# A change to a kernel

A Trainium2 kernel in raw Bass. Each change is traced through the code before it is run; then its result is given, and at the end why.

## The inputs

From the reference program:

~~~python
kernel_name = 'mk_adaln_ffn_d1_seqx_r2_9d275b'
~~~

The reference program's inputs, by name, type and shape:

~~~text
x: float32 [16, 512, 512]
fside_16xSxS_0: float32 [16, 512, 512]
cond_64: float32 [16, 64]
mask_BxS_bk0: bool [16, 512]
L0_cond_g_in: float32 [512]
L0_cond_null_attn_bias: float32 [16]
L0_cond_Wq: float32 [512, 1024]
L0_cond_Wkv: float32 [512, 128]
L0_cond_Wo: float32 [1024, 512]
L0_cond_g_out: float32 [512]
L0_ffn_norm_weight: float32 [512]
L0_ffn_router_weight: float32 [16, 512]
L0_ffn_router_bias: float32 [16]
L0_ffn_fc1_weight: float32 [16, 2048, 512]
L0_ffn_fc1_bias: float32 [16, 2048]
L0_ffn_fc2_weight: float32 [16, 512, 2048]
L0_ffn_fc2_bias: float32 [16, 512]
~~~

## The kernel

This version passes the check below. Parts that the changes do not touch are left out, as marked.

~~~python
from contextlib import ExitStack
import concourse.bass as bass
import concourse.mybir as mybir
from concourse.alu_op_type import AluOpType as ALU
F32 = mybir.dt.float32
F32R = mybir.dt.float32r
BF16 = mybir.dt.bfloat16
I32 = mybir.dt.int32
U32 = mybir.dt.uint32
U8 = mybir.dt.uint8
I16 = mybir.dt.int16
U16 = mybir.dt.uint16
ACT = mybir.ActivationFunctionType
AX_X = mybir.AxisListType.X
P = 128
B, S, D = 16, 512, 512
H, DH = 16, 64
E, F = 16, 2048
N = B * S
NT = N // P
# ... lines 21 to 23 left out
CAP = N // E
CT = CAP // P
FT = F // P
# ... lines 27 to 35 left out
EP = E + 2
# ... lines 37 to 53 left out
    def __init__(self, eng, sem, base=0):
        self.eng, self.sem, self.base, self.n = eng, sem, base, 0
# ... lines 56 to 67 left out
def alone(eng, passed):
    eng.sem_inc(passed, 1)
def make_lists(nc, ctx, io, keep):
    with ExitStack() as scope:
        def sb(name, shape, dt=F32):
            return scope.enter_context(nc.sbuf_tensor("lists_" + name, shape, dt))
        def sem(name):
            return ctx.enter_context(nc.semaphore("lists_" + name))
# ... lines 76 to 92 left out
        begin = sb("begin", [P, NT])
# ... lines 94 to 104 left out
        with nc.Block() as block:
            @block.sync
            def _(sp):
                sp.dma_start(mask8[:, :], io["mask"].to_broadcast([P, N])).then_inc(mask_in, 16)
# ... lines 109 to 111 left out
                sp.dma_start(keep["null_k"][:, :], io["null_k"].to_broadcast([P, DH])).then_inc(const_in, 16)
                for name in ("g_out", "norm_w"):
                    sp.dma_start(keep[name][:, :], io[name].to_broadcast([P, D])).then_inc(const_in, 16)
                sp.dma_start(keep["null_bias"][:, :], io["null_bias"].to_broadcast([P, H])).then_inc(const_in, 16)
                sp.dma_start(keep["router_b"][:, :], io["router_b"].to_broadcast([P, E])).then_inc(const_in, 16)
                sp.dma_start(keep["router_wT"][:, :, :], io["router_wT"]).then_inc(const_in, 16)
                for group in keep["signals"].values():
                    for signal in group:
                        sp.sem_inc(signal, 1)
# ... lines 121 to 223 left out
def attend(nc, ctx, io, keep):
    with ExitStack() as scope:
# ... lines 226 to 229 left out
        def sem(name):
            return signals[name][0]
# ... lines 232 to 268 left out
        bank = [scope.enter_context(nc.psum_tensor(f"attend_bank{n}", [P, 512], F32)) for n in range(8)]
# ... lines 270 to 330 left out
        with nc.Block() as block:
# ... lines 332 to 639 left out
            def _(dve):
# ... lines 641 to 689 left out
                def highest(n, c):
                    g = slice(c * GH, (c + 1) * GH)
# ... lines 692 to 709 left out
                def probs_part(n, c):
                    g = slice(c * GH, (c + 1) * GH)
# ... lines 712 to 731 left out
                def scale_new(n, b):
                    g = slice(b * 4, (b + 1) * 4)
# ... lines 734 to 737 left out
                def out_parts(n, b):
                    g = slice(b * 4, (b + 1) * 4)
# ... lines 740 to 761 left out
                nc.vector.tensor_copy(flat(state[:, 0, :, :]), null_col[:, :].to_broadcast([P, KO * P])).then_inc(begun, 1)
# ... lines 763 to 767 left out
                def logits_elsewhere(n):
                    done(dve, logits_kept, n)
                    spare = bias[:, 0:NT * E // P, :].rearrange("p h j -> p (h j)").rearrange("p (t e) -> p t e", e=E)
                    nc.vector.tensor_tensor(spare, keep["logits"][:, NONE, :].unsqueeze(1).to_broadcast([P, NT, E]),
# ... lines 772 to 843 left out
            def _(pe):
# ... lines 845 to 861 left out
                def queries(n, a):
                    done(pe, qx_done, n)
                    cols = slice(a * 512, (a + 1) * 512)
# ... lines 865 to 881 left out
                def products(n, b):
# ... lines 883 to 885 left out
                    for t in range(2):
                        place = slice(DH - t * DH, 3 * DH - t * DH)
                        heads = slice(8 * b + t, 8 * b + 8, 2)
# ... lines 889 to 895 left out
                def project(n):
                    if isinstance(n, int) and n == 0:
# ... lines 898 to 1068 left out
def route_and_experts(nc, ctx, io, keep):
    HALF = CAP // 2
    Q = FT // 2
    G = E * Q
    A11, A12, A22, S1, S2, S3, S4 = range(7)
    B11, B22, B21, T1, T3, T2, T4 = range(7)
    RAW_B12, RAW_B11, RAW_B22, RAW_B21 = range(4)
# ... lines 1076 to 1083 left out
    LA, LB = 32, CAP // 32
    WHOLE = 1.5 * 2 ** 23
    SOURCE, WEIGHT, TOKEN = range(3)
    with ExitStack() as scope:
# ... lines 1088 to 1090 left out
        def sem(name):
            return ctx.enter_context(nc.semaphore("experts_" + name))
# ... lines 1093 to 1109 left out
        x_raw = sb("x_raw", [P, 4, 2, HALF])
# ... lines 1111 to 1114 left out
        pos_b = sb("pos_b", [P, EP, NT], BF16)
        ids_a = sb("ids_a", [P, LA], BF16)
        ids_b = sb("ids_b", [P, LB], BF16)
# ... lines 1118 to 1121 left out
        named = sb("named", [P, NT, 3, LB], BF16)
        list_i = sb("list_i", [LA, LB // CT, 3, CT], I32)
        name_f = sb("name_f", [LA, LB])
        ahead = sb("ahead", [P, 3, CT], U32)
# ... lines 1126 to 1135 left out
        b_a, b_b, b_c = bank("b_a"), bank("b_b"), bank("b_c")
        b_y = [bank(f"b_y{c}") for c in range(CT)]
        b_turn = bank("b_turn")
        halves = [t[:, :, :].rearrange("p a b -> p (a b)")[:, n * W:(n + 1) * W] for t in (rows, y) for n in range(2)]
        halves += [x_raw[:, :, :, :].rearrange("p a k t -> p (a k t)")[:, n * W:(n + 1) * W] for n in range(2)]
# ... lines 1141 to 1162 left out
        share = sb("share", [P, 1])
        same_r, same_h, ident_r = [h_lo[:, 0, 0, n * P:(n + 1) * P] for n in range(3)]
        same_i, same, before = p1_copy[:, 0:P].bitcast(I32), p1_copy[:, P:2 * P], p5_copy[:, 0:P]
        tile_id = sb("tile_id", [P, NT])
# ... lines 1167 to 1173 stand in the diff
        iota_ready, same_int, same_ready, before_ready = (
            sem("iota_ready"), sem("same_int"), sem("same_ready"), sem("before_ready"))
        counted_d, counted_a, summed = sem("counted_d"), sem("counted_a"), sem("summed")
        limit_ready, next_limit_ready, met_ready = sem("limit_ready"), sem("next_limit_ready"), sem("met_ready")
# ... lines 1178 to 1185 stand in the diff
        first_rows = [sem(f"first_rows{c}") for c in range(CT)]
        by_row = keep["logits"][:, 0:NT, :].rearrange("p (l j) e -> p j l e", j=J)
        lg_by_row = lg.rearrange("p (j l e) -> p j l e", l=L, e=E)
        high = key.bitcast(I16).rearrange("p (w two) -> p w two", two=2)[:, :, 1]
# ... lines 1190 to 1205 left out
        hot_step, hot_ready, list_summed, name_ready, list_ready, list_moved = (
            sem("hot_step"), sem("hot_ready"), sem("list_summed"), sem("name_ready"), sem("list_ready"),
# ... lines 1208 to 1213 left out
        def side_of(tensor, side, blocks):
            return tensor[:, bass.ds(side, 1), blocks, :, :].rearrange("p o b k t -> p (o b k t)")
        with nc.Block() as block:
            @block.sync
            def _(sp):
# ... lines 1219 to 1225 left out
                def load_b2(e):
                    sp.wait_ge(y_based, CT + e * CT)
                    sp.dma_start(b2[:, :], io["b2"][bass.ds(e, 1), :].to_broadcast([P, D])).then_inc(b2_in, 16)
# ... lines 1229 to 1237 left out
                sp.wait_ge(meta_ready, 2)
                sp.wait_ge(x_turned, KD)
                for n in range(L):
                    sp.dma_start(keep["meta_dram"].rearrange("(p t) c -> p t c", t=NT)[:, n * J:(n + 1) * J, :],
                                 gate[:, :, :].rearrange("p (j l) c -> p l j c", l=L)[:, n, :, :]).then_inc(meta_out, 16)
# ... lines 1243 to 1246 left out
                with sp.Fori(0, E - 1) as e:
                    for q in range(1, Q + 1):
                        if q == 4:
                            load_b2(e)
                        sp.wait_ge(w1_lo_done, 2 * (e * Q + q + 2))
                        load_w1(e * Q + (q + 3), (q + 1) % 2)
                        sp.wait_ge(w2_lo_done, e * Q + q + 1)
                        load_w2(e * Q + (q + 2), q % 2)
                last = E - 1
                for q in range(1, Q):
                    if q == 4:
                        load_b2(last)
                    g = last * Q + q
# ... lines 1260 to 1266 left out
            def _(pool):
                def weight_sums(turn, g, slot):
                    pool.wait_ge(w1_in[slot], (turn + 1) * 16)
                    if not (isinstance(g, int) and g < 2):
                        pool.wait_ge(w1_lo_done, (g - 1) * 2)
                    alone(pool, passed)
                    a21, a11, a12, a22 = [w1_raw[:, slot, n, :] for n in range(4)]
                    s1, s2, s3, s4 = [s_raw[:, slot, n, :] for n in range(4)]
                    nc.gpsimd.tensor_tensor(s1, a21, a22, ALU.add).then_inc(s_done, 1)
                    nc.gpsimd.tensor_tensor(s3, a11, a21, ALU.subtract).then_inc(s_done, 1)
                    pool.wait_ge(s_done, g * 4 + 1)
                    nc.gpsimd.tensor_tensor(s2, s1, a11, ALU.subtract).then_inc(s_done, 1)
                    pool.wait_ge(s_done, g * 4 + 3)
                    nc.gpsimd.tensor_tensor(s4, a12, s2, ALU.subtract).then_inc(s_done, 1)
                def move_list(n):
                    pool.wait_ge(list_ready, 3 * (n + 1))
                    alone(pool, passed)
                    pool.dma_start(ahead[:, :, :].rearrange("p f c -> p (f c)"),
                                   list_i[:, :, :, :].rearrange("a q f c -> a (q f c)").bitcast(U32)).then_inc(list_moved, 16)
                def fetch_meta(n):
                    pool.wait_ge(list_moved, (n + 1) * 16)
                    alone(pool, passed)
                    if isinstance(n, int) and n == 0:
                        pool.wait_ge(meta_out, 16 * L)
# ... lines 1291 to 1293 left out
                    for c in range(CT):
                        pool.indirect_dma_start(rows_meta[:, c, :], None, keep["meta_dram"],
                                                bass.IndirectOffsetOnAxis(ahead[:, WEIGHT, c:c + 1], 0)).then_inc(meta_in, 16)
                def fetch_rows(n):
                    pool.wait_ge(list_moved, (n + 1) * 16)
                    alone(pool, passed)
                    first = isinstance(n, int) and n == 0
                    if not first:
                        pool.wait_ge(x_turned, n * KD)
                        alone(pool, passed)
                    for c in range(CT):
                        pool.indirect_dma_start(rows[:, c, :], None, keep["xn_dram"],
                                                bass.IndirectOffsetOnAxis(ahead[:, SOURCE, c:c + 1], 0))\
                            .then_inc(first_rows[c] if first else rows_in, 16)
                def keep_ids(n):
                    nc.gpsimd.tensor_copy(next_ids[:, :], ahead[:, TOKEN, :]).then_inc(next_ready, 1)
                def adopt(n):
                    pool.wait_ge(next_ready, 2 * (n + 1))
                    alone(pool, passed)
                    nc.gpsimd.tensor_copy(ids[:, :], next_ids[:, :]).then_inc(ids_ready, 1)
                    nc.gpsimd.tensor_copy(weight[:, :], next_weight[:, :]).then_inc(weight_ready, 1)
                    pool.wait_ge(weight_ready, n + 1)
                    pool.wait_ge(ids_ready, n + 1)
                    alone(pool, passed)
# ... lines 1318 to 1334 left out
                pool.iota(ids_b[:, :], [[2, LB]], base=1 - LB, channel_multiplier=0,
                          allow_small_or_imprecise_dtypes=True).then_inc(iota_ready, 1)
                pool.memset(pos_a[:, E:EP, :], -1.0).then_inc(iota_ready, 1)
                pool.memset(pos_b[:, E:EP, :], 0.0).then_inc(iota_ready, 1)
# ... lines 1339 to 1341 left out
                weight_sums(0, 0, 0)
                weight_sums(0, 1, 1)
                for a in range(2):
                    half = slice(a * NT // 2, (a + 1) * NT // 2)
                    pool.wait_ge(first_hot, a + 1)
                    alone(pool, passed)
                    nc.gpsimd.tensor_tensor(named[:, half, 1, :], hot_b[:, half, :],
                                            from_ids[:, half].unsqueeze(2).to_broadcast([P, NT // 2, LB]),
                                            ALU.mult).then_inc(first_from, 1)
# ... lines 1351 to 1364 stand in the diff
                    for q in range(3, Q + 2):
                        weight_sums(e * (Q // 2) + (q + 2) // 2, e * Q + (q + 2), q % 2)
                        if q == 7:
                            move_list(e + 2)
                        elif q == 8:
                            fetch_meta(e + 2)
                    add_rows(e)
                    weight_sums(e * (Q // 2) + (Q + 4) // 2, e * Q + (Q + 4), 0)
                    pool.wait_ge(y_added, (e + 1) * CT * 16)
                    adopt(e + 1)
                for q in range(3, Q - 2):
                    weight_sums((E - 1) * (Q // 2) + (q + 2) // 2, (E - 1) * Q + q + 2, q % 2)
# ... lines 1377 to 1380 left out
            def _(act):
                def split_w1_raw(turn, slot):
                    act.wait_ge(w1_in[slot], (turn + 1) * 16)
                    nc.scalar.activation(w1_hi[:, slot, 0:3, :], w1_raw[:, slot, 1:4, :], ACT.Copy).then_inc(w1_hi_done, 1)
                def split_w1_sums(g, slot):
                    act.wait_ge(s_done, (g + 1) * 4)
                    nc.scalar.activation(w1_hi[:, slot, 3:7, :], s_raw[:, slot, :, :], ACT.Copy)\
                        .then_inc(w1_hi_done, 1)
                def x_copy(n, k, source):
                    first = RAW_B12 if k < 2 else RAW_B22
                    act.wait_ge(x_turned, n * KD + k + 1)
                    nc.scalar.activation(x_raw[:, first:first + 2, k % 2, :],
                                         source[:, :].rearrange("p (b t) -> p b t", t=HALF), ACT.Copy)\
                        .then_inc(x_raw_ready, 1)
                def split_x_raw(n, side):
                    act.wait_ge(x_raw_ready, n * KD)
                    alone(act, passed)
                    nc.scalar.activation(side_of(x_hi, side, slice(B11, T1)),
                                         x_raw[:, RAW_B11:, :, :].rearrange("p b k t -> p (b k t)"), ACT.Copy)\
                        .then_inc(x_hi_ready, 1)
                def split_x_sums(n, side):
                    act.wait_ge(t_ready, (n + 1) * 8)
                    alone(act, passed)
                    nc.scalar.activation(side_of(x_hi, side, slice(T1, T4 + 1)),
# ... lines 1405 to 1412 left out
                def first_split(out, source):
                    nc.scalar.activation(side_of(x_hi, 0, slice(out, out + 1)), source, ACT.Copy).then_inc(first_hi, 1)
                def first_sum_split(out, ready):
                    act.wait_ge(t_ready, ready)
                    first_split(out, y[:, out - T1, :])
                def first_raw(out, source):
                    nc.scalar.activation(x_raw[:, out, :, :].rearrange("p k t -> p (k t)"), source, ACT.Copy)\
                        .then_inc(first_raw_ready, 1)
                def period(e, q, g, turn, ahead=True, begin=(), middle=(), end=()):
                    slot = q % 2
                    act.wait_ge(product_done, g * 7 + 1)
                    nc.scalar.activation(p1_copy[:, :], b_a[:, 0:HALF], ACT.Copy).then_inc(copy_done, 1)
                    for extra in begin:
                        extra()
                    act.wait_ge(product_done, 3 if isinstance(g, int) and g == 0 else g * 7 + 2)
                    nc.scalar.activation(p5_copy[:, :], b_b[:, 0:HALF], ACT.Copy).then_inc(copy_done, 1)
                    if ahead:
                        split_w1_raw(turn + (1 if q % 2 else 0), 1 - slot)
                        split_w1_sums(g + 1, 1 - slot)
                    act.wait_ge(product_done, g * 7 + 4)
                    nc.scalar.activation(u2_copy[:, :], b_a[:, 0:HALF], ACT.Copy).then_inc(copy_done, 1)
                    for extra in middle:
                        extra()
                    act.wait_ge(w2_in[slot], (turn + 1) * 16)
                    if not (isinstance(g, int) and g == 0):
                        act.wait_ge(fc2_done, g)
                    nc.scalar.activation(w2_hi[:, slot, :], w2_raw[:, slot, :], ACT.Copy).then_inc(w2_hi_done, 1)
                    if q == 0:
                        act.wait_ge(b1_ready, e + 1)
                    act.wait_ge(sum_done, g * 3 + 2)
                    nc.scalar.activation(h[:, 0, :], h[:, 0, :], ACT.Gelu,
                                         bias=b1_now[:, 2 * q:2 * q + 1]).then_inc(gelu_done, 1)
                    act.wait_ge(gelu_done, g * 3 + 1)
                    nc.scalar.activation(h_hi[:, slot, 0, :], h[:, 0, :], ACT.Copy).then_inc(h_hi_done, 1)
                    act.wait_ge(sum_done, g * 3 + 3)
                    nc.scalar.activation(h[:, 1, HALF:CAP], h[:, 1, HALF:CAP], ACT.Gelu,
                                         bias=b1_now[:, 2 * q + 1:2 * q + 2]).then_inc(gelu_done, 1)
                    act.wait_ge(product_done, g * 7 + 7)
                    nc.scalar.activation(h[:, 1, 0:HALF], b_a[:, 0:HALF], ACT.Gelu,
                                         bias=b1_now[:, 2 * q + 1:2 * q + 2]).then_inc(gelu_done, 1)
                    act.wait_ge(gelu_done, g * 3 + 3)
                    nc.scalar.activation(h_hi[:, slot, 1, :], h[:, 1, :], ACT.Copy).then_inc(h_hi_done, 1)
                    for extra in end:
                        extra()
# ... lines 1457 to 1460 left out
                for n in range(ROUNDS):
                    act.wait_ge(limit_ready, n + 1)
                    for k, cols, out in ((1, slice(0, W), slice(0, W)), (3, slice(CUT, W), slice(W, 2 * W - CUT))):
# ... lines 1464 to 1467 left out
                    elif n == 6:
                        act.wait_ge(shifted, 4)
                        nc.scalar.activation(gate[:, :, :], gate[:, :, :], ACT.Exp).then_inc(exp_ready, 1)
                    elif n == 8:
# ... lines 1472 to 1477 stand in the diff
                    nc.scalar.activation(named[:, half, 2, :], hot_b[:, half, :], ACT.Copy, scale=part_id[:, 0:1])\
                        .then_inc(first_part, 1)
                act.wait_ge(b1_in, 16)
                nc.scalar.activation(warm[:, :], b1[:, 0, 0:1], ACT.Gelu).then_inc(passed, 1)
                adopt_b1(0)
                act.wait_ge(x_turned, 1)
                first_raw(RAW_B11, b_b11[:, :])
                first_split(B11, b_b11[:, :])
                act.wait_ge(x_turned, 2)
                first_split(B21, b_b21[:, :])
                act.wait_ge(x_turned, 3)
                first_raw(RAW_B12, b_b12[:, :])
                act.wait_ge(x_turned, 4)
# ... lines 1491 to 1497 stand in the diff
                        middle, end = (), ()
                        if q == 4:
                            middle = (lambda: x_copy(e + 1, 0, b_c),)
                            end = (lambda: x_copy(e + 1, 1, b_turn),)
                        elif q == 5:
                            middle = (lambda: x_copy(e + 1, 2, b_c),)
                            end = (lambda: x_copy(e + 1, 3, b_turn),)
                        elif q == 6:
                            middle = (lambda: split_x_raw(e + 1, side),)
                            end = (lambda: split_x_sums(e + 1, side),)
                        elif q == Q - 1:
                            end = (lambda: adopt_b1(e + 1),)
                        period(e, q, e * Q + q, e * (Q // 2) + q // 2, middle=middle, end=end)
                    period(e + 1, 0, e * Q + Q, e * (Q // 2) + Q // 2,
                           end=tuple(lambda c=c: scale_row(e, c) for c in range(CT)))
                for q in range(1, Q):
                    g = (E - 1) * Q + q
                    period(E - 1, q, g, g // 2, ahead=q < Q - 1)
# ... lines 1516 to 1518 left out
            def _(dve):
                def split_w1(g, slot, part):
                    dve.wait_ge(w1_hi_done, g * 2 + part + 1)
                    of, source = ((slice(0, 3), w1_raw[:, slot, 1:4, :]), (slice(3, 7), s_raw[:, slot, :, :]))[part]
                    nc.vector.tensor_tensor(w1_lo[:, slot, of, :], source, f32(w1_hi[:, slot, of, :]), ALU.subtract)\
                        .then_inc(w1_lo_done, 1)
                def digit(of, n, tiles, times):
                    return of[:, bass.ds(n, 1), tiles].rearrange("p o t -> p t o")\
                        .to_broadcast([P, tiles.stop - tiles.start, times])
# ... lines 1528 to 1542 stand in the diff
                                                    ALU.mult).then_inc(hot_step, 1)
                    else:
                        dve.wait_ge(hot_step, (n - 1) * 4 + 4)
                        nc.vector.tensor_scalar(named[:, :, 2, :], named[:, :, 2, :], part_id[:, :], None,
                                                ALU.mult).then_inc(hot_ready, 1)
                def first_list(a):
                    half = slice(a * NT // 2, (a + 1) * NT // 2)
                    nc.vector.tensor_tensor(hot_b[:, half, :], digit(pos_b, 0, half, LB),
                                            ids_b[:, :].unsqueeze(1).to_broadcast([P, NT // 2, LB]),
                                            ALU.is_equal).then_inc(first_hot, 1)
                    nc.vector.tensor_tensor(hot_a[:, half, :], digit(pos_a, 0, half, LA),
                                            ids_a[:, :].unsqueeze(1).to_broadcast([P, NT // 2, LA]),
                                            ALU.is_equal).then_inc(hot_ready, 1)
                    dve.wait_ge(first_hot, a + 1)
                    nc.vector.tensor_tensor(named[:, half, 0, :], hot_b[:, half, :],
                                            tile_ids[:, half].unsqueeze(2).to_broadcast([P, NT // 2, LB]),
                                            ALU.mult).then_inc(hot_ready, 1)
                def weigh(n):
                    dve.wait_ge(meta_in, (n + 1) * CT * 16)
                    nc.vector.tensor_reduce(chosen_sum[:, :], rows_meta[:, :, :], AX_X, ALU.add).then_inc(weight_step, 1)
                    dve.wait_ge(weight_step, n * 4 + 1)
                    nc.vector.tensor_scalar(none_chosen[:, :], chosen_sum[:, :], 0.0, None, ALU.is_equal).then_inc(weight_step, 1)
                    dve.wait_ge(weight_step, n * 4 + 2)
                    nc.vector.tensor_tensor(chosen_sum[:, :], chosen_sum[:, :], none_chosen[:, :], ALU.add).then_inc(weight_step, 1)
                    dve.wait_ge(weight_step, n * 4 + 3)
                    nc.vector.reciprocal(chosen_sum[:, :], chosen_sum[:, :]).then_inc(weight_step, 1)
                    dve.wait_ge(weight_step, n * 4 + 4)
                    if not (isinstance(n, int) and n == 0):
                        dve.wait_ge(weight_ready, n)
                    nc.vector.tensor_tensor(next_weight[:, :], rows_meta[:, :, bass.ds(n, 1)].rearrange("p c o -> p (c o)"),
                                            chosen_sum[:, :], ALU.mult).then_inc(next_ready, 1)
                def name(n):
                    dve.wait_ge(list_summed, n + 1)
                    nc.vector.tensor_copy(name_f[:, :], b_turn[0:LA, 2 * LB:3 * LB]).then_inc(name_ready, 1)
                    dve.wait_ge(name_ready, n + 1)
                    if not (isinstance(n, int) and n == 0):
                        dve.wait_ge(list_moved, n * 16)
                    tile, origin = [b_turn[0:LA, f * LB:(f + 1) * LB].rearrange("a (q c) -> a q c", c=CT) for f in range(2)]
                    part = name_f[:, :].rearrange("a (q c) -> a q c", c=CT)
                    for f, left, by, right in ((SOURCE, origin, P, part), (WEIGHT, part, NT, tile), (TOKEN, tile, P, part)):
                        nc.vector.scalar_tensor_tensor(list_i[:, :, f, :], left, float(by), right, ALU.mult, ALU.add)\
                            .then_inc(list_ready, 1)
                def split_x_raw(n, side):
                    dve.wait_ge(x_hi_ready, (n - 1) * 2 + 1)
                    nc.vector.tensor_tensor(side_of(x_lo, side, slice(B11, T1)),
                                            x_raw[:, RAW_B11:, :, :].rearrange("p b k t -> p (b k t)"),
                                            f32(side_of(x_hi, side, slice(B11, T1))), ALU.subtract).then_inc(x_lo_ready, 1)
                def split_x_sums(n, side):
                    dve.wait_ge(x_hi_ready, (n - 1) * 2 + 2)
                    nc.vector.tensor_tensor(side_of(x_lo, side, slice(T1, T4 + 1)),
                                            y[:, :, :].rearrange("p b n -> p (b n)"),
                                            f32(side_of(x_hi, side, slice(T1, T4 + 1))), ALU.subtract).then_inc(x_lo_ready, 1)
# ... lines 1595 to 1601 left out
                def first_low(out, source, ready):
                    dve.wait_ge(first_hi, ready)
                    nc.vector.tensor_tensor(side_of(x_lo, 0, slice(out, out + 1)), source,
                                            f32(side_of(x_hi, 0, slice(out, out + 1))), ALU.subtract).then_inc(first_lo, 1)
                def x_first(n, k, source):
                    dve.wait_ge(x_raw_ready, (n - 1) * KD + k + 1)
                    x_sum(T1, k, source[:, 0:HALF], x_raw[:, RAW_B11, k, :])
                def x_others(n, k, source):
                    dve.wait_ge(x_raw_ready, (n - 1) * KD + k + 3)
                    x_sum(T3, k, source[:, 0:HALF], x_raw[:, RAW_B12, k, :])
# ... lines 1612 to 1614 left out
                    x_sum(T4, k, source[:, HALF:CAP], sum_at(T2, k))
                def base_row(n, c):
# ... lines 1617 to 1620 left out
                    else:
                        dve.wait_ge(fc2_done, 1 + (n + 1) * Q)
                    nc.vector.tensor_tensor(y[:, c, :], b_y[c][:, :], b2[:, :], ALU.add).then_inc(y_based, 1)
                def period(q, g, ahead=True, middle=(), end=()):
                    slot = q % 2
                    dve.wait_ge(product_done, g * 7 + 3)
                    dve.wait_ge(copy_done, g * 3 + 1)
                    if not (isinstance(g, int) and g == 0):
                        dve.wait_ge(fc2_done, g)
                        dve.wait_ge(h_lo_done, g * 2)
                    nc.vector.tensor_tensor(h[:, 0, 0:HALF], p1_copy[:, :], b_c[:, 0:HALF], ALU.add)\
                        .then_inc(sum_done, 1)
                    if ahead:
                        for part in range(2):
                            split_w1(g + 1, 1 - slot, part)
                    dve.wait_ge(product_done, g * 7 + 5)
                    dve.wait_ge(copy_done, g * 3 + 3)
                    nc.vector.tensor_tensor(h[:, 0, HALF:CAP], u2_copy[:, :], b_b[:, 0:HALF], ALU.add)\
                        .then_inc(sum_done, 1)
                    dve.wait_ge(product_done, g * 7 + 6)
                    nc.vector.tensor_tensor(h[:, 1, HALF:CAP], p5_copy[:, :], b_a[:, 0:HALF], ALU.add)\
                        .then_inc(sum_done, 1)
                    dve.wait_ge(w2_hi_done, g + 1)
                    nc.vector.tensor_tensor(w2_lo[:, slot, :], w2_raw[:, slot, :], f32(w2_hi[:, slot, :]), ALU.subtract)\
                        .then_inc(w2_lo_done, 1)
                    dve.wait_ge(h_hi_done, g * 2 + 1)
                    nc.vector.tensor_tensor(h_lo[:, slot, 0, :], h[:, 0, :], f32(h_hi[:, slot, 0, :]),
                                            ALU.subtract).then_inc(h_lo_done, 1)
                    for extra in middle:
                        extra()
                    dve.wait_ge(h_hi_done, g * 2 + 2)
                    nc.vector.tensor_tensor(h_lo[:, slot, 1, :], h[:, 1, :], f32(h_hi[:, slot, 1, :]),
                                            ALU.subtract).then_inc(h_lo_done, 1)
                    for extra in end:
                        extra()
                step = Count(dve, r_step)
                soft = Count(dve, r_soft)
                def tiles(a, n):
                    return slice(a * NT // n, (a + 1) * NT // n)
# ... lines 1660 to 1688 left out
                def shares():
                    dve.wait_ge(iota_ready, 9)
                    soft.inc(nc.vector.tensor_scalar(ids_b[:, :], ids_b[:, :], 1.0 / (2 * LB), None, ALU.mult))
# ... lines 1692 to 1694 left out
                def search(r):
# ... lines 1696 to 1698 left out
                    for k, cols, out in ((2, slice(0, W), slice(0, W)), (3, slice(0, CUT), slice(W, W + CUT))):
# ... lines 1700 to 1717 left out
                    else:
                        nc.vector.scalar_tensor_tensor(now[:, :], steps[:, :].to_broadcast([P, 4]), step_of(r),
                                                       next_limit[:, :], ALU.mult, ALU.add).then_inc(limit_ready, 1)
                for a in range(2):
                    js = slice(a * J // 2, (a + 1) * J // 2)
# ... lines 1723 to 1725 left out
                nc.vector.tensor_scalar(same, same_i, 0.0, None, ALU.is_equal).then_inc(same_ready, 1)
# ... lines 1727 to 1745 left out
                for a in range(2):
                    cols = slice(a * HW, (a + 1) * HW)
# ... lines 1748 to 1762 left out
                step.step(nc.vector.tensor_scalar(equal, rest, found[1][:, :], None, ALU.is_equal))
                nc.vector.tensor_tensor_scan(rank_e, equal, zero, 0.0, ALU.add, ALU.add).then_inc(eq_ranked, 1)
                dve.wait_ge(gt_summed, 1)
                nc.vector.scalar_tensor_tensor(flag_g, rank_g, b_gt[:, 0:1], greater, ALU.add, ALU.mult).then_inc(flag_ready, 1)
                dve.wait_ge(eq_summed, 1)
                for a in range(2):
                    cols = slice(a * HW, (a + 1) * HW)
                    nc.vector.scalar_tensor_tensor(flag_e[:, cols], rank_e[:, cols], b_eq[:, 0:1], equal[:, cols],
                                                   ALU.add, ALU.mult).then_inc(flag_ready, 1)
                def places(which, a):
                    turned = b_pos[a][:, :].rearrange("p (t e) -> p e t", e=E)
                    return nc.vector.tensor_scalar(place[:, which, tiles(a, 2)], turned[:, which, :],
                                                   CAP - (LB - 1) / 2.0, 1.0 / LB, ALU.add, ALU.mult)
                def digits(which):
                    step.step(nc.vector.tensor_scalar(pos_a[:, which, :], place[:, which, :], WHOLE, -WHOLE, ALU.add, ALU.add))
                    step.step(nc.vector.tensor_tensor(pos_b[:, which, :], place[:, which, :], pos_a[:, which, :], ALU.subtract))
                def chosen(a):
                    held = gate[:, tiles(a, 2), :].rearrange("p t e -> p (t e)")
                    nc.vector.scalar_tensor_tensor(held, b_pos[a][:, :], 0.0, held, ALU.is_lt, ALU.mult).then_inc(meta_ready, 1)
                first, others = slice(0, 1), slice(1, E)
                for a in range(2):
                    dve.wait_ge(pos_turned, a + 1)
                    step.inc(places(first, a))
                step.wait()
                soft.wait()
                digits(first)
                for a in range(2):
                    first_list(a)
                split_w1(0, 0, 0)
                name(0)
                for a in range(2):
# ... lines 1794 to 1806 stand in the diff
                first_low(B21, b_b21[:, :], 2)
                dve.wait_ge(first_raw_ready, 2)
                first_sum(T1, raw_b12, raw_b11)
                dve.wait_ge(first_raw_ready, 3)
# ... lines 1811 to 1813 left out
                first_sum(T3, raw_b22, raw_b12)
                dve.wait_ge(t_ready, 4)
                first_sum(T4, b_b21[:, :], y[:, T2 - T1, :])
                first_low(T2, y[:, T2 - T1, :], 4)
# ... lines 1818 to 1841 stand in the diff
                        elif q == 6:
                            middle = (lambda: name(e + 2),)
# ... lines 1844 to 1852 stand in the diff
                    base_row(E - 1, c)
            @block.tensor
            def _(pe):
                def make_list(n):
                    first = isinstance(n, int) and n == 0
                    if not first:
                        pe.wait_ge(hot_ready, 4 + n)
                    for t in range(NT):
                        if first and t % (NT // 2) == 0:
                            half = t // (NT // 2) + 1
                            pe.wait_ge(hot_ready, 2 * half)
                            pe.wait_ge(first_from, half)
                            pe.wait_ge(first_part, half)
                        last = nc.tensor.matmul(b_turn[0:LA, 0:3 * LB], hot_a[:, t, :],
                                                named[:, t, :, :].rearrange("p f b -> p (f b)"),
                                                start=(t == 0), stop=(t == NT - 1))
                    last.then_inc(list_summed, 1)
# ... lines 1870 to 1876 left out
                def product(target, slot, w, side, x, first, last_in):
                    for k in range(2):
                        cols = slice(k * P, (k + 1) * P)
                        left_hi, left_lo = w1_hi[:, slot, w, cols], w1_lo[:, slot, w, cols]
                        right_hi = x_hi[:, bass.ds(side, 1), x, k, :].rearrange("p o t -> p (o t)")
                        right_lo = x_lo[:, bass.ds(side, 1), x, k, :].rearrange("p o t -> p (o t)")
                        for i, (left, right) in enumerate(((left_hi, right_hi), (left_hi, right_lo), (left_lo, right_hi))):
                            last = nc.tensor.matmul(target[:, 0:HALF], left, right, start=first and k == 0 and i == 0,
                                                    stop=last_in and k == 1 and i == 2, skip_group_check=True)
                    last.then_inc(product_done, 1)
                def fc2(e, q, f, c):
# ... lines 1888 to 1890 left out
                    cols = slice(c * P, (c + 1) * P)
                    last = matmul3(nc, b_y[c][:, :], (h_hi[:, slot, f, cols], h_lo[:, slot, f, cols]),
                                   (w2_hi[:, slot, f * D:(f + 1) * D], w2_lo[:, slot, f * D:(f + 1) * D]),
                                   q == 0 and f == 0, q == Q - 1 and f == 1)
                    if f == 1 and c == CT - 1:
                        last.then_inc(fc2_done, 1)
                    elif f == 1 and q == Q - 1:
# ... lines 1898 to 1904 left out
                def period(e, q, g, side, rows=None, after_c0=None, after_p4=None, turned=None):
# ... lines 1906 to 1911 left out
                    product(b_a, slot, A11, side, B11, True, False)
# ... lines 1913 to 1915 left out
                    product(b_b, slot, S1, side, T1, True, False)
                    if turned is not None:
                        turned()
                    product(b_c, slot, A12, side, B21, True, True)
# ... lines 1920 to 1922 left out
                    product(b_a, slot, S2, side, T2, False, False)
                    if rows is not None:
                        fc2(*rows, 0, 1)
                    if after_c0 is not None:
                        after_c0()
                    pe.wait_ge(copy_done, g * 3 + 2)
                    product(b_b, slot, S4, side, B22, False, True)
                    pe.wait_ge(copy_done, g * 3 + 3)
                    product(b_a, slot, S3, side, T3, False, False)
# ... lines 1932 to 1935 left out
                    product(b_a, slot, A22, side, T4, False, True)
# ... lines 1937 to 1942 left out
                def turn_next(n, k, g):
                    if k % 2 == 0:
                        pe.wait_ge(sum_done, g * 3 + 1)
                    elif k == 1:
                        pe.wait_ge(list_ready, 3 * (n + 1))
                    else:
                        pe.wait_ge(t_ready, n * 8 + 2)
                    turn(n, k, b_c if k % 2 == 0 else b_turn)
                def list_after(n):
                    pe.wait_ge(t_ready, n * 8)
                    make_list(n)
# ... lines 1954 to 1975 left out
                pe.wait_ge(flag_ready, 1)
# ... lines 1977 to 1979 left out
                for j in range(J):
                    if j % 4 == 0:
                        pe.wait_ge(flag_ready, j // 4 + 2)
                    last = nc.tensor.matmul(b_pos[j // 4][:, (j % 4) * P:(j % 4 + 1) * P], flag_e[:, j * P:(j + 1) * P],
                                            ident_r, start=False, stop=j % 4 == 3, skip_group_check=True)
                    if j % 4 == 3:
                        last.then_inc(pos_turned, 1)
# ... lines 1987 to 1995 stand in the diff
                        last = nc.tensor.transpose(target[:, at:at + P], rows[:, c, k * P:(k + 1) * P], keep["ident"][:, :])
                        if c % 2 == 1 and k % 2 == 1:
                            last.then_inc(x_turned, 1)
                pe.wait_ge(w1_lo_done, 1)
# ... lines 2000 to 2005 left out
                product(b_b, 0, S1, 0, T1, True, False)
# ... lines 2007 to 2011 left out
                product(b_b, 0, S4, 0, B22, False, True)
                pe.wait_ge(copy_done, 3)
                pe.wait_ge(first_lo, 6)
                product(b_a, 0, S3, 0, T3, False, False)
# ... lines 2016 to 2028 stand in the diff
                            after_p4 = lambda: turn_next(e + 1, (q - 4) * 2 + 1, e * Q + q)
                        elif q == 6:
# ... lines 2031 to 2038 stand in the diff
                for c in range(1, CT):
                    for f in range(2):
                        fc2(E - 1, Q - 1, f, c)
# ... lines 2042 to 2119 left out
~~~

## The check

Each version is built for the chip and then run in the instruction-level simulator with its race detector on. The run must end, and the outputs must be finite and agree with the reference within bounds. A version can fail by a data race, a semaphore race, a deadlock, NaN or inf, wrong values, a read of memory that it has not written, or a refusal by the build. The simulator fills memory that was never written with NaN and refuses most reads of bytes that still belong to an earlier tile. The race detector takes semaphore waits and drains, with what follows from them, as order. Queue order serves between TensorE's matmuls and transposes, except in the row-tile case below; on another engine it does not order a compute instruction's write after an earlier compute instruction's read, whatever the distance. It also counts as data races, when nothing orders them, two engines on one PSUM bank and 32-partition quadrant, reads included; two matmuls from different row tiles of one tiling mode into one bank and quadrant; and two Pool instructions in which different Q7 cores both read or both write the same 16 partitions, the cores being counted from each operand's start partition. A wait on an engine's compute instruction covers its earlier compute instructions. Most reads of SBUF or PSUM bytes last written under another tensor's name are refused, padding included.

## Change 1, to the kernel above

~~~diff
--- before.py
+++ after.py
@@ -1167,7 +1167,7 @@
         source = sb("source", [P, NT])
         b_val, b_pos = b_y[0:2], b_y[2:4]
         b_met, b_gt, b_eq = b_a, b_b, b_c
-        b_b11, b_b21, b_b12, b_b22 = b_y
+        b_b11, b_b21, b_b12, b_b22 = b_y[0], b_y[1], b_b, b_turn
         hot_b = zero.bitcast(BF16)[:, 0:NT * LB].rearrange("p (t b) -> p t b", b=LB)
         lg_ready = sem("lg_ready")
         val_turned, val_ready, key_ready, low_ready = sem("val_turned"), sem("val_ready"), sem("key_ready"), sem("low_ready")
@@ -1178,8 +1178,8 @@
         shifted, exp_ready = sem("shifted"), sem("exp_ready")
         gt_ranked, eq_ranked, gt_summed, eq_summed = (
             sem("gt_ranked"), sem("eq_ranked"), sem("gt_summed"), sem("eq_summed"))
-        flag_ready, pos_turned, pos_read, meta_ready, meta_out = (
-            sem("flag_ready"), sem("pos_turned"), sem("pos_read"), sem("meta_ready"), sem("meta_out"))
+        flag_ready, pos_turned, meta_ready, meta_out = (
+            sem("flag_ready"), sem("pos_turned"), sem("meta_ready"), sem("meta_out"))
         r_step, r_soft = sem("r_step"), sem("r_soft")
         first_hot, first_from, first_part = sem("first_hot"), sem("first_from"), sem("first_part")
         first_raw_ready, first_hi, first_lo, weight_step = sem("first_raw_ready"), sem("first_hi"), sem("first_lo"), sem("weight_step")
@@ -1351,14 +1351,14 @@
                 move_list(0)
                 fetch_rows(0)
                 weight_sums(1, 2, 0)
+                weight_sums(1, 3, 1)
                 fetch_meta(0)
                 keep_ids(0)
-                weight_sums(1, 3, 1)
                 pool.wait_ge(x_copied, 16)
-                adopt(0)
+                weight_sums(2, 4, 0)
                 move_list(1)
                 fetch_meta(1)
-                weight_sums(2, 4, 0)
+                adopt(0)
                 with pool.Fori(0, E - 1) as e:
                     fetch_rows(e + 1)
                     keep_ids(e + 1)
@@ -1472,6 +1472,10 @@
                         split_w1_raw(0, 0)
                     elif n == 9:
                         split_w1_sums(0, 0)
+                    elif n == 10:
+                        split_w1_raw(0, 1)
+                    elif n == 11:
+                        split_w1_sums(1, 1)
                 for a in range(2):
                     half = slice(a * NT // 2, (a + 1) * NT // 2)
                     act.wait_ge(first_hot, a + 1)
@@ -1491,7 +1495,8 @@
                 first_raw(RAW_B22, b_b22[:, :])
                 first_sum_split(T1, 2)
                 first_sum_split(T2, 4)
-                period(0, 0, 0, 0, begin=(lambda: first_split(B22, b_b22[:, :]), lambda: first_sum_split(T3, 6), lambda: first_sum_split(T4, 8)))
+                period(0, 0, 0, 0, ahead=False,
+                       begin=(lambda: first_split(B22, x_raw[:, RAW_B22, :, :].rearrange("p k t -> p (k t)")), lambda: first_sum_split(T3, 6), lambda: first_sum_split(T4, 8)))
                 with act.Fori(0, E - 1) as e:
                     side = act.snap((e + 1) % 2)
                     for q in range(1, Q):
@@ -1528,15 +1533,15 @@
                 def hot(n, part):
                     if part == 0:
                         dve.wait_ge(list_summed, n)
+                        nc.vector.tensor_tensor(named[:, :, 2, :], digit(pos_b, n, slice(0, NT), LB),
+                                                ids_b[:, :].unsqueeze(1).to_broadcast([P, NT, LB]),
+                                                ALU.is_equal).then_inc(hot_step, 1)
+                    elif part == 1:
                         nc.vector.tensor_tensor(hot_a[:, :, :], digit(pos_a, n, slice(0, NT), LA),
                                                 ids_a[:, :].unsqueeze(1).to_broadcast([P, NT, LA]),
                                                 ALU.is_equal).then_inc(hot_step, 1)
-                    elif part == 1:
-                        nc.vector.tensor_tensor(named[:, :, 2, :], digit(pos_b, n, slice(0, NT), LB),
-                                                ids_b[:, :].unsqueeze(1).to_broadcast([P, NT, LB]),
-                                                ALU.is_equal).then_inc(hot_step, 1)
                     elif part == 2:
-                        dve.wait_ge(hot_step, (n - 1) * 4 + 2)
+                        dve.wait_ge(hot_step, (n - 1) * 4 + 1)
                         for f, numbers in ((0, tile_ids), (1, from_ids)):
                             nc.vector.tensor_tensor(named[:, :, f, :], named[:, :, 2, :],
                                                     numbers[:, :].unsqueeze(2).to_broadcast([P, NT, LB]),
@@ -1794,13 +1799,12 @@
                     step.inc(places(others, a))
                 for a in range(2):
                     chosen(a)
+                split_w1(0, 0, 1)
                 step.wait()
-                dve.wait_ge(meta_ready, 2)
-                dve.sem_inc(pos_read, 1)
                 digits(others)
-                split_w1(0, 0, 1)
+                for part in range(2):
+                    split_w1(1, 1, part)
                 hot(1, 0)
-                hot(1, 1)
                 raw_b11, raw_b12, raw_b22 = [x_raw[:, b, :, :].rearrange("p k t -> p (k t)") for b in (RAW_B11, RAW_B12, RAW_B22)]
                 dve.wait_ge(first_raw_ready, 1)
                 first_low(B11, raw_b11, 1)
@@ -1818,24 +1822,28 @@
                 first_low(B22, raw_b22, 5)
                 first_low(T3, y[:, T3 - T1, :], 6)
                 first_low(T4, y[:, T4 - T1, :], 7)
+                dve.wait_ge(meta_ready, 2)
                 dve.sem_inc(y_based, CT)
-                period(0, 0)
-                hot(1, 2)
-                hot(1, 3)
-                weigh(0)
-                name(1)
-                with dve.Fori(0, E - 1) as e:
-                    side = dve.snap((e + 1) % 2)
+                period(0, 0, ahead=False, end=(lambda: hot(1, 2),))
+                def of_expert(e, side):
+                    first = isinstance(e, int)
                     for q in range(1, Q):
                         middle, end = (), ()
-                        if q == 2:
+                        if first and q == 1:
+                            middle = (lambda: hot(1, 1),)
+                            end = (lambda: hot(1, 3),)
+                        elif first and q == 2:
+                            middle = (lambda: weigh(0), lambda: name(1))
+                        elif q == (3 if first else 2):
                             end = (lambda: hot(e + 2, 0), lambda: hot(e + 2, 1))
-                        elif q == 3:
+                        elif not first and q == 3:
                             middle = (lambda: weigh(e + 1),)
                             end = (lambda: hot(e + 2, 2), lambda: hot(e + 2, 3))
                         elif q == 4:
                             middle = (lambda: x_first(e + 1, 0, b_c),)
                             end = (lambda: x_first(e + 1, 1, b_turn),)
+                            if first:
+                                end += (lambda: hot(e + 2, 2), lambda: hot(e + 2, 3))
                         elif q == 5:
                             middle = (lambda: x_others(e + 1, 0, b_c),)
                             end = (lambda: x_others(e + 1, 1, b_turn),)
@@ -1844,9 +1852,14 @@
                             end = (lambda: split_x_raw(e + 1, side),)
                         elif q == 7:
                             middle = (lambda: split_x_sums(e + 1, side),)
+                            if first:
+                                end = (lambda: weigh(1),)
                         period(q, e * Q + q, middle=middle, end=end)
                     period(0, e * Q + Q, middle=(lambda: base_row(e, 0),),
                            end=tuple(lambda c=c: base_row(e, c) for c in range(1, CT)))
+                of_expert(0, 1)
+                with dve.Fori(1, E - 1) as e:
+                    of_expert(e, dve.snap((e + 1) % 2))
                 for q in range(1, Q):
                     period(q, (E - 1) * Q + q, ahead=q < Q - 1)
                 for c in range(CT):
@@ -1987,9 +2000,9 @@
                 pe.sem_inc(fc2_done, 1)
                 make_list(0)
                 for c in range(CT):
+                    pe.wait_ge(first_rows[c], 16)
                     if c == 2:
-                        pe.wait_ge(pos_read, 1)
-                    pe.wait_ge(first_rows[c], 16)
+                        pe.wait_ge(list_ready, 3)
                     for k in range(KD):
                         target = ((b_b11, b_b21), (b_b12, b_b22))[c // 2][k // 2]
                         at = (k % 2) * HALF + (c % 2) * P
@@ -2016,13 +2029,13 @@
                 pe.wait_ge(sum_done, 3)
                 pe.wait_ge(first_lo, 7)
                 product(b_a, 0, A22, 0, T4, False, True)
-                pe.wait_ge(list_ready, 3)
-                make_list(1)
-                with pe.Fori(0, E - 1) as e:
-                    side = pe.snap(e % 2)
+                def of_expert(e, side, next_side):
+                    first = isinstance(e, int)
                     for q in range(1, Q):
                         after_c0, after_p4, turned = None, None, None
-                        if q in (4, 5):
+                        if first and q == 2:
+                            after_c0 = lambda: make_list(1)
+                        elif q in (4, 5):
                             after_c0 = lambda: turn_next(e + 1, (q - 4) * 2, e * Q + q)
                             if q == 5:
                                 turned = lambda: pe.wait_ge(t_ready, (e + 1) * 8 + 1)
@@ -2031,8 +2044,10 @@
                             after_c0 = lambda: list_after(e + 2)
                             turned = lambda: pe.wait_ge(t_ready, (e + 1) * 8 + 5)
                         period(e, q, e * Q + q, side, (e, q - 1), after_c0, after_p4, turned)
-                    side = pe.snap((e + 1) % 2)
-                    period(e + 1, 0, e * Q + Q, side, (e, Q - 1))
+                    period(e + 1, 0, e * Q + Q, next_side, (e, Q - 1))
+                of_expert(0, 0, 1)
+                with pe.Fori(1, E - 1) as e:
+                    of_expert(e, pe.snap(e % 2), pe.snap((e + 1) % 2))
                 for q in range(1, Q):
                     period(E - 1, q, (E - 1) * Q + q, (E - 1) % 2, (E - 1, q - 1))
                 fc2_first(E - 1, Q - 1, G - 1)
~~~

### Trace

**1. Hunks in order.** Sizes: CAP = 512, CT = 4, HALF = 256, Q = 8, LB = 16, KD = 4.
- Names: `b_b12`, `b_b22` move from `b_y[2]`, `b_y[3]` to `b_b`, `b_turn`.
- Semaphores: `pos_read` is dropped.
- Pool: `weight_sums(1, 3, 1)` and `weight_sums(2, 4, 0)` move up; `adopt(0)` now follows `fetch_meta(1)`.
- ACT: the slot 1 split of `w1` moves into rounds 10 and 11; `period(0…)` takes `ahead=False`; `first_split(B22)` reads `x_raw`.
- DVE: `hot` parts 0 and 1 swap and part 2 waits one lower; `split_w1` calls move; a `meta_ready` wait moves; expert 0 is peeled with a new placement of `hot`, `weigh`, `name`.
- PE: c = 2 waits `list_ready` 3; expert 0 is peeled; `make_list(1)` moves into q = 2.

**2. Banks `b_b` and `b_turn`.** Is either still being read when the transposes write it? `b_b` was `b_gt`; its DVE read is the instruction that makes `flag_ready` 1, which PE passed (`pe.wait_ge(flag_ready, 1)`). `b_turn` holds list 0; `name(0)` reads it in four instructions, the last three raising `list_ready` to 3, and PE waits 3 before c = 2. `name(0)` itself needs only `list_summed` 1, from `make_list(0)` before the transposes, so there is no cycle. Next writers: `product(b_b, 0, S1, 0, T1…)` consumes T1, which DVE forms after `first_raw_ready` 2, hence after ACT's read of `b_b12`. `b_turn` is next written by `make_list(1)` after `hot_ready` 5, long after `first_raw(RAW_B22)`. The two banks are safe.

**3. The new read of `x_raw` by ACT.** ACT wrote block RAW_B22 itself; queue order alone does not make that visible. `first_sum_split(T2, 4)` waits `t_ready` 4 beforehand. The printed DVE line `dve.wait_ge(first_raw_ready, 3)` stands before three omitted lines, where T2 = B22 − T1 must be formed. Through that the ACT write is complete. Both operands cover 512 elements.

**4. `pos_read` removed.** It held the transposes off `b_y[2:4]`, which they no longer touch. The next writer there is `fc2` of expert 0. It needs `h_lo`, made by DVE after `chosen`; a wait on a DVE instruction covers the earlier ones. Could `x_raw` writes now overtake `place` or `gate`? Formerly `digits(others)` read `place` after the `pos_read` increment, so `place` could not lie where the subsequently released writes landed; SP reads `gate` only after `x_turned` 4, so `gate` could not either. SP keeps its own `meta_ready` wait.

**5. `w1` splits.** `w1_hi_done` runs 1, 2 (g 0), 3, 4 (g 1, rounds 10 and 11). `split_w1_sums(1, 1)` needs `s_done` 8, from Pool's early `weight_sums(0, 1, 1)`. DVE's `split_w1(1, 1, …)` waits 3 and 4, giving `w1_lo_done` 4. ACT period q = 1 writes g = 2 as 5, 6, and DVE's period q = 1 raises `w1_lo_done` to 6. Nothing is split twice or skipped. The value of ROUNDS and the aliases of `w1_hi`, `w1_lo` are left out, so they cannot be tested.

**6. Pool against the others, as a possible cycle.** `weight_sums(1, 3, 1)` needs `w1_lo_done` 4, reached before DVE's period 0. `weight_sums(2, 4, 0)` needs 6 (DVE period 1) and SP's load, which also needs 6. `move_list(1)` needs `list_ready` 6: DVE q = 2 `name(1)`, needing PE `make_list(1)` at q = 2, needing `hot_ready` 4 + 1 from `hot(1, 3)` at the end of q = 1. `fetch_meta(1)` has an omitted wait; could it need `adopt(0)`? In the loop `fetch_meta(e + 2)` already precedes `adopt(e + 1)`, so such a wait would have hung before. `adopt(0)` needs `next_ready` 2: `keep_ids(0)` and `weigh(0)`. Then `fetch_rows(1)` feeds PE's q = 4. DVE period 3 splits g = 4 with `s_done` 20, already issued. The chain advances.

**7. `keep_ids(0)` reads `ahead`, `move_list(1)` rewrites it.** `adopt(0)`, whose wait on `next_ready` stood between, has moved. Between them now is `weight_sums(2, 4, 0)`, which waits `s_done` 17 and 19 on its own Pool instructions; those cover the earlier `keep_ids(0)`.

**8. `hot` counts.** For n = 1 the order is part 0 (1), part 2 waits 1 (2, 3), part 1 (4), part 3 waits 4. For n = 2 part 2 waits 5, its `named` write; part 3 waits 8. `hot(1, 1)` overwrites `hot_a` after `list_summed` 1 was met; `hot(2, 0)` waits `list_summed` 2, from PE q = 2. `hot(2, 3)` ends q = 4, before PE's `list_after(2)` needs `hot_ready` 6.

**9. `weigh(1)` now follows `name(2)`.** Formerly `weigh(1)` at q = 3 observed `meta_in` 128 before `name(2)` at q = 6. Now it ends q = 7, while Pool's `move_list(2)` waits only `list_ready` 9. Is `fetch_meta(1)` still reading `ahead[:, WEIGHT, …]`? The later `fetch_rows(1)` on the same software queue is awaited by PE before turning, and that leads through `t_ready` 16, `make_list(2)` and `name(2)` to `list_ready` 9. The Trainium skill's DMA page says a later descriptor's completion on one engine queue implies that earlier ones have finished reading, and software generation posts from all 16 engines. The offsets are consumed when Pool builds the descriptors, earlier still. Whether the detector credits that is not printed. Pool's intervening `s_done` waits also cover its earlier instructions.

**10. `weigh(1)` and its neighbours.** It waits `weight_ready` 1 (`adopt(0)`) and `meta_in` 128, both issued before the Pool loop. `next_weight` is thus not overwritten early, and `next_ready` cannot reach 3 before `adopt(0)`.

**11. Peeled experts.** Expert 0 uses side 0 with next side 1, as `snap` gave. The Fori starts at 1, and g = 8 closes expert 0. `base_row(0, c)` takes an integer for the first time. Its visible `else` waits `fc2_done` 1 + (n + 1)·Q = 9, matching `fc2`, which separates c = CT − 1 from the other rows. The lambdas run within their own q.

**12. Weighing.** No certain fault appears in the printed lines. The riskiest access is `move_list(2)` over `ahead` after `fetch_meta(1)`; it is closed by the chain from `fetch_rows(1)`'s `rows_in` to `list_ready` 9. What remains is a possible data race there, or an unseen alias. The forecast is a pass.

Verdict before the run: it passes the check (chance of passing: 62 in 100).

### Result

The version passed the check. It also gave the right result on a Trainium2 chip.

## Why change 1 passed

A near version deadlocked:

~~~text
DeadlockException: Deadlock detected!
simulate(): machine quiescent with 38 timeline(s) still parked — deadlock:
  core 0 I-10203: parked on SemWait { wait: SyncWait { sync_type: semaphore, id: 138, ant_name: Some("experts_sum_done"), wait_mode: sem_ge_imm, wait_value: Some(6), wait_reg: None }, receive_overhead_ns: 29 }
  core 0 I-12902: parked on SemWait { wait: SyncWait { sync_type: semaphore, id: 143, ant_name: Some("experts_w1_lo_done"), wait_mode: sem_ge_reg, wait_value: None, 
~~~

From that version to this one:

~~~diff
--- before.py
+++ after.py
@@ -1534,13 +1534,13 @@
                     if part == 0:
                         dve.wait_ge(list_summed, n)
+                        nc.vector.tensor_tensor(named[:, :, 2, :], digit(pos_b, n, slice(0, NT), LB),
+                                                ids_b[:, :].unsqueeze(1).to_broadcast([P, NT, LB]),
+                                                ALU.is_equal).then_inc(hot_step, 1)
+                    elif part == 1:
                         nc.vector.tensor_tensor(hot_a[:, :, :], digit(pos_a, n, slice(0, NT), LA),
                                                 ids_a[:, :].unsqueeze(1).to_broadcast([P, NT, LA]),
                                                 ALU.is_equal).then_inc(hot_step, 1)
-                    elif part == 1:
-                        nc.vector.tensor_tensor(named[:, :, 2, :], digit(pos_b, n, slice(0, NT), LB),
-                                                ids_b[:, :].unsqueeze(1).to_broadcast([P, NT, LB]),
-                                                ALU.is_equal).then_inc(hot_step, 1)
                     elif part == 2:
-                        dve.wait_ge(hot_step, (n - 1) * 4 + 2)
+                        dve.wait_ge(hot_step, (n - 1) * 4 + 1)
                         for f, numbers in ((0, tile_ids), (1, from_ids)):
                             nc.vector.tensor_tensor(named[:, :, f, :], named[:, :, 2, :],
@@ -1805,5 +1805,5 @@
                 for part in range(2):
                     split_w1(1, 1, part)
-                hot(1, 1)
+                hot(1, 0)
                 raw_b11, raw_b12, raw_b22 = [x_raw[:, b, :, :].rearrange("p k t -> p (k t)") for b in (RAW_B11, RAW_B12, RAW_B22)]
                 dve.wait_ge(first_raw_ready, 1)
@@ -1831,5 +1831,5 @@
                         middle, end = (), ()
                         if first and q == 1:
-                            middle = (lambda: hot(1, 0),)
+                            middle = (lambda: hot(1, 1),)
                             end = (lambda: hot(1, 3),)
                         elif first and q == 2:
~~~

The place most easily broken is the first `hot` chain, now spread over four places on DVE: `hot(1, 0)` before the periods, `hot(1, 2)` at the end of `period(0, 0, ahead=False, ...)`, `hot(1, 1)` in the middle of q = 1 and `hot(1, 3)` at its end. Part 2 waits for a count that earlier instructions of the same queue must supply. Here `hot(1, 0)` writes `named[:, :, 2, :]` and raises `hot_step` to 1. `dve.wait_ge(hot_step, (n - 1) * 4 + 1)` asks for 1 and passes. Part 2 then gives 2 and 3, `hot(1, 1)` gives 4, and part 3 waits for 4.

In the near version the early call was `hot(1, 1)`, so the count was 1, while part 2 waited for `(n - 1) * 4 + 2` = 2. The missing increment was `hot(1, 0)`, in the middle of q = 1, behind that wait. DVE blocked itself after period 0 with `sum_done` at 3. The parked wait `experts_sum_done` for 6 is likely PE's for g = 1. The register wait on `experts_w1_lo_done` is likely SP's in its loop: it needs 6, and DVE had given 4. The rule comes from the code: an engine's wait cannot be met by an increment later in its own stream.

The trace in hindsight. The forecast was right. Step 8 decided it: it counts 1, then 2 and 3, then 4, with part 2 waiting for 1; for n = 2 it finds 5 and 8, and both recount correctly. Step 12 ranks `move_list(2)` as riskiest, but the near run points to the `hot_step` order, which step 8 had closed. One statement is false: step 11 says that `base_row(0, c)` takes an integer for the first time, but the unchanged line `base_row(E - 1, c)` already passed one; the forecast does not rest on it.

Steps 3, 6 and 9 lean on left-out lines: the T2 sum, the wait inside `fetch_meta`, and PE's wait on `rows_in`. In step 9, "Pool's intervening `s_done` waits also cover its earlier instructions" does not by itself show that a DMA has finished; that was a guess. The pass settles the doubts over `ahead` and the aliases for the checker. The chip's right result does not prove either free of a race.

To carry over. When the parts of a counted chain on one engine are reordered or spread over a pipeline, replay the queue with the counter's value at each wait. Check that every increment a wait asks for stands before it or comes from an engine that can still advance.
